# A change to a kernel

A Trainium2 kernel in raw Bass. Each change is traced through the code before it is run; then its result is given, and at the end why.

## The inputs

From the reference program:

~~~python
kernel_name = 'mk_dlrm_tower_d1_rec_r8_03b613'
~~~

The reference program's inputs, by name, type and shape:

~~~text
r_dense_proj: float32 [2048, 128]
ids: int32 [2048, 26]
tbl_0: float32 [12500, 128]
tbl_1: float32 [12500, 128]
tbl_2: float32 [125000, 128]
tbl_3: float32 [1000, 128]
tbl_4: float32 [12500, 128]
tbl_5: float32 [12500, 128]
tbl_6: float32 [12500, 128]
tbl_7: float32 [1250, 128]
tbl_8: float32 [12500, 128]
tbl_9: float32 [1250, 128]
tbl_10: float32 [1250, 128]
tbl_11: float32 [12500, 128]
tbl_12: float32 [1000, 128]
tbl_13: float32 [1000, 128]
tbl_14: float32 [1000, 128]
tbl_15: float32 [1250, 128]
tbl_16: float32 [1000, 128]
tbl_17: float32 [1000, 128]
tbl_18: float32 [1000, 128]
tbl_19: float32 [1000, 128]
tbl_20: float32 [1000, 128]
tbl_21: float32 [1250, 128]
tbl_22: float32 [1250, 128]
tbl_23: float32 [1250, 128]
tbl_24: float32 [12500, 128]
tbl_25: float32 [1250, 128]
W_top1: float32 [607, 512]
b_top1: float32 [512]
W_top2: float32 [512, 256]
b_top2: float32 [256]
W_top3: float32 [256, 1]
~~~

## The kernel

This version passes the check below.

~~~python
import concourse.bass as bass
from concourse import mybir
from contextlib import ExitStack
P = 128
TABLE_ROWS = [12500, 12500, 125000, 1000, 12500, 12500, 12500, 1250, 12500, 1250, 1250, 12500, 1000,
              1000, 1000, 1250, 1000, 1000, 1000, 1000, 1000, 1250, 1250, 1250, 12500, 1250]
BATCH, D, H1, H2 = 2048, 128, 512, 256
FEATURES = len(TABLE_ROWS)
VECS = FEATURES + 1
TILES = BATCH // P
PAIRS = TILES // 2
COLS = 2 * P
SELECTED = [4, 13, 14, 15, 17, 18, 19, 20]
SELECT_ROWS = 1000
CHUNKS = 8
SEL_P = SELECT_ROWS // CHUNKS
NSEL = len(SELECTED)
RAW_SLOTS = 6
BANKS_SEL = NSEL // 2
SEL_STEPS = BANKS_SEL * CHUNKS
GROUPS = [(1, 1, 3), (5, 1, 4), (9, 1, 4), (22, 1, 4), (16, 5, 3)]
NGROUPS = len(GROUPS)
SLOT_OF_GROUP = [sum(n for _, _, n in GROUPS[:g]) for g in range(NGROUPS)]
NGATHER = sum(n for _, _, n in GROUPS)
N_PER = VECS - 1
RECTANGLES = [[(0, 8, 11, 27)],
              [(8, 17, 17, 27), (0, 4, 4, 11), (0, 3, 1, 4)],
              [(17, 22, 22, 27), (8, 12, 12, 17), (4, 8, 8, 11), (4, 7, 5, 8), (8, 11, 9, 12),
               (12, 16, 13, 17), (17, 21, 18, 22), (22, 26, 23, 27)]]
PLACED = []
CHUNK_SIZES = []
for _k, _rectangles in enumerate(RECTANGLES):
    _row = 0
    for _n0, _n1, _m0, _m1 in _rectangles:
        PLACED.append((_k, _row, (_n0, _n1, _m0, _m1)))
        _row += (_n1 - _n0) * (_m1 - _m0)
    CHUNK_SIZES.append(_row)
NPAIRCHUNKS = len(CHUNK_SIZES)
PACKS = 16 * len(PLACED)
HC1, HC2 = H1 // P, H2 // P
GRAM_ROWS = 16
STEPS = ["select0", "group00", "select1", "group01", "select2", "hidden1_0", "group02", "select3", "hidden1_1",
         "group03", "group04", "hidden1_2", "products00", "hidden1_3", "products01", "group10", "hidden2_0",
         "group11", "hidden2_1", "group12", "group13", "group14", "out0", "out1", "products10", "products11"]
NEXT_ONEHOT = "hidden1_3"
MBANKS = 4
USES = []
for _step in STEPS:
    if _step.startswith("select"):
        USES += [f"table{2 * int(_step[-1]) + h}" for h in range(2)]
    elif _step[:5] not in ("group", "produ"):
        USES.append(_step)
MLP_USES = HC1 + HC2 + 2
TILE_USES = HC1 + HC2 + 1
def pair_row(n, m):
    return D + n * N_PER - n * (n - 1) // 2 + (m - n - 1)
def weight_rows():
    for k, row, (n0, n1, m0, m1) in PLACED:
        for n in range(n0, n1):
            m = max(m0, n + 1)
            yield k, row + (n - n0) * (m1 - m0) + (m - m0), pair_row(n, m), m1 - m
def dlrm_tower(nc, dense, ids, tables, w1, b1, w2, b2, w3, ids_scratch, out):
    f32, f32r, f16, i32 = mybir.dt.float32, mybir.dt.float32r, mybir.dt.float16, mybir.dt.int32
    ALU = mybir.AluOpType
    ACT = mybir.ActivationFunctionType
    ctx = ExitStack()
    with ctx:
        def sb(name, shape, dt=f32):
            return ctx.enter_context(nc.sbuf_tensor(name, shape, dt))
        def bank(name):
            return ctx.enter_context(nc.psum_tensor(name, [P, 512], f32))
        def sem(name):
            return ctx.enter_context(nc.semaphore(name))
        ident = sb("ident", [P, P])
        row_number_i = sb("row_number_i", [P, CHUNKS], i32)
        row_number = sb("row_number", [P, CHUNKS])
        ids_all = sb("ids_all", [P, TILES, FEATURES], i32)
        ids_sel = sb("ids_sel", [P, TILES, NSEL])
        ids_sel_t = sb("ids_sel_t", [TILES * NSEL, P], f16)
        ids_spread = sb("ids_spread", [P, 2, NSEL, P], f16)
        gather_ids = sb("gather_ids", [P, 2, FEATURES], i32)
        gathered = sb("gathered", [P, 2, NGATHER, D])
        dense_t = sb("dense_t", [P, BATCH])
        table_hi = sb("table_hi", [P, NSEL, CHUNKS * D], f32r)
        table_lo = sb("table_lo", [P, NSEL, CHUNKS * D], f32r)
        onehot = sb("onehot", [P, CHUNKS, 2, COLS], f32r)
        vecs = sb("vecs", [P, COLS, VECS])
        dense_rows = vecs[:, :, :].rearrange("p b n -> p (b n)")[:, 0:TILES * D].rearrange("p (t d) -> p t d", d=D)
        products_all = sb("products", [P, 2, N_PER, P])
        products = products_all[0:N_PER, :, :, :]
        table_raw = products_all[:, :, :, :].rearrange("p s m b -> p (s m b)")[:, 0:RAW_SLOTS * CHUNKS * D] \
            .rearrange("p (k d) -> p k d", k=RAW_SLOTS)
        packed = sb("packed", [P, NPAIRCHUNKS, COLS])
        w1_dense = sb("w1_dense", [P, H1])
        w1_tail = sb("w1_tail", [P, H1])
        w1_pairs = sb("w1_pairs", [P, NPAIRCHUNKS, H1])
        w2_sb = sb("w2_sb", [P, HC1, H2])
        small_rows = sb("small_rows", [HC1 + 2 * HC2, P])
        small = sb("small", [P, HC1 + 2 * HC2])
        hidden1 = sb("hidden1", [P, HC1, COLS])
        hidden2 = sb("hidden2", [P, HC2, COLS])
        y = sb("y", [P, TILES])
        bank_t = [bank(f"bank_t{k}") for k in range(2)]
        bank_g = [bank(f"bank_g{k}") for k in range(2)]
        bank_m = [bank(f"bank_m{k}") for k in range(MBANKS)]
        s_ident0, s_ident, s_iota, s_consts = sem("s_ident0"), sem("s_ident"), sem("s_iota"), sem("s_consts")
        s_ids, s_dense, s_small = sem("s_ids"), sem("s_dense"), sem("s_small")
        s_raw = [sem(f"s_raw{k}") for k in range(RAW_SLOTS)]
        s_w1d, s_w = sem("s_w1d"), sem("s_w")
        s_ids_f = sem("s_ids_f")
        s_ids_t, s_scratch = sem("s_ids_t"), sem("s_scratch")
        s_zero = sem("s_zero")
        s_setup = sem("s_setup")
        s_setup_act = sem("s_setup_act")
        s_hi, s_lo = sem("s_hi"), sem("s_lo")
        s_w1sum = sem("s_w1sum")
        s_refill = sem("s_refill")
        s_gids = sem("s_gids")
        s_gath = [[sem(f"s_gath{s}_{g}") for g in range(NGROUPS)] for s in range(2)]
        s_spread = sem("s_spread")
        s_onehot = sem("s_onehot")
        s_sel = sem("s_sel")
        s_t = sem("s_t")
        s_t_act, s_t_dve = sem("s_t_act"), sem("s_t_dve")
        s_g = sem("s_g")
        s_g_act, s_g_dve = sem("s_g_act"), sem("s_g_dve")
        s_pack = [sem(f"s_pack{s}") for s in range(2)]
        s_pack_last = [[sem(f"s_pack_last{s}_{k}") for k in range(NPAIRCHUNKS)] for s in range(2)]
        s_mlp = sem("s_mlp")
        s_m_act = sem("s_m_act")
        s_out = sem("s_out")
        block = ctx.enter_context(nc.Block())
        def use_of(i, what):
            if isinstance(i, int) and i == 0:
                return int(what[-1])
            return i * len(USES) + (USES.index(what) - MLP_USES)
        def bank_of(i, what):
            first = isinstance(i, int) and i == 0
            return bank_m[(int(what[-1]) if first else USES.index(what)) % MBANKS]
        LAST_USE = len(USES) * PAIRS - MLP_USES
        def cols_of(s):
            return slice(s * P, (s + 1) * P)
        @block.sync
        def _(sp):
            sp.dma_start(ids_all[:, :, :], ids.rearrange("(p t) f -> p t f", t=TILES)).then_inc(s_ids, 16)
            def load_table(k):
                src = tables[SELECTED[k] - 1].rearrange("(p c) d -> p (c d)", c=CHUNKS)
                if k >= RAW_SLOTS:
                    sp.wait_ge(s_hi, k - RAW_SLOTS + 1)
                    sp.wait_ge(s_lo, k - RAW_SLOTS + 1)
                lead = SEL_P // 16 * 16
                sp.dma_start(table_raw[0:lead, k % RAW_SLOTS, :], src[0:lead, :]).then_inc(s_raw[k % RAW_SLOTS], 16)
                sp.dma_start(table_raw[lead:SEL_P, k % RAW_SLOTS, :], src[lead:SEL_P, :]).then_inc(s_raw[k % RAW_SLOTS], 16)
            def load_spread(i):
                if isinstance(i, int):
                    src = ids_scratch[i * 2 * NSEL:(i + 1) * 2 * NSEL, :]
                else:
                    src = ids_scratch[bass.ds(i * (2 * NSEL), 2 * NSEL), :]
                sp.dma_start(ids_spread[:, :, :, :].rearrange("p s k b -> p (s k b)"),
                             src.rearrange("(a r) b -> a (r b)", a=1).to_broadcast([P, COLS * NSEL])) \
                    .then_inc(s_spread, 16)
            for k in range(2):
                load_table(k)
            sp.wait_ge(s_ids_t, 1)
            sp.dma_start(ids_scratch[:, :], ids_sel_t[:, :]).then_inc(s_scratch, 16)
            sp.wait_ge(s_scratch, 16)
            load_spread(0)
            for k in range(2, NSEL):
                load_table(k)
            sp.dma_start(w1_dense[:, :], w1[0:D, :]).then_inc(s_w1d, 16)
            sp.dma_start(w1_tail[:, :], w1[D + VECS * N_PER // 2:, :]).then_inc(s_w1d, 16)
            sp.dma_start(w2_sb[:, :, :], w2.rearrange("(k p) n -> p k n", p=P)).then_inc(s_w, 16)
            sp.wait_ge(s_zero, 1)
            for k, row, at, count in weight_rows():
                sp.dma_start(w1_pairs[row:row + count, k, :], w1[at:at + count, :]).then_inc(s_w, 16)
            def pack(i, s, first, last):
                t = i * 2 + s
                if not first and s == 0:
                    sp.wait_ge(s_mlp, i * MLP_USES + (HC1 - MLP_USES))
                sp.wait_ge(s_g_act, t * 2 + 2)
                sp.wait_ge(s_g_dve, t * 2 + 2)
                for k, row, (n0, n1, m0, m1) in PLACED:
                    sp.dma_start(packed[row:row + (n1 - n0) * (m1 - m0), k, cols_of(s)],
                                 products[n0:n1, s, m0 - 1:m1 - 1, :]) \
                        .then_inc(s_pack_last[s][k] if last else s_pack[s], 16)
            def iteration(i, first, last):
                if not last:
                    sp.wait_ge(s_onehot, i * SEL_STEPS + SEL_STEPS)
                    load_spread(i + 1)
                for s in range(2):
                    pack(i, s, first, last)
            iteration(0, True, False)
            with sp.Fori(1, PAIRS - 1) as i:
                iteration(i, False, False)
            iteration(PAIRS - 1, False, True)
            sp.wait_ge(s_m_act, LAST_USE + 2 * TILE_USES)
            sp.dma_start(out.rearrange("(p t) o -> p (t o)", t=TILES), y[:, :]).then_inc(s_out, 16)
            sp.wait_ge(s_out, 16)
        @block.gpsimd
        def _(pool):
            pool.memset(ident[:, :], 0.0).then_inc(s_ident0, 1)
            pool.iota(row_number_i[:, :], pattern=[[1, CHUNKS]], base=0, channel_multiplier=CHUNKS).then_inc(s_iota, 1)
            pool.wait_ge(s_ident0, 1)
            pool.affine_select(out=ident[:, :], in_=ident[:, :], compare_op=ALU.not_equal, fill=1.0,
                               base=0, pattern=[[-1, P]], channel_multiplier=1).then_inc(s_ident, 1)
            pool.wait_ge(s_ids, 16)
            pool.tensor_copy(gather_ids[:, 0, :], ids_all[:, 0, :]).then_inc(s_gids, 1)
            def gather_tile(i, s, first, last):
                t = i * 2 + s
                pool.wait_ge(s_gids, t + 1)
                for g, (n0, step, count) in enumerate(GROUPS):
                    if not first:
                        pool.wait_ge(s_t, t * NGROUPS + (g + 1 - 2 * NGROUPS))
                        pool.sem_inc(s_refill, 1)
                    for j in range(count):
                        f = n0 + j * step - 1
                        pool.indirect_dma_start(
                            out=gathered[:, s, SLOT_OF_GROUP[g] + j, :], out_offset=None, in_=tables[f][:, :],
                            in_offset=bass.IndirectOffsetOnAxis(ap=gather_ids[:, s, f:f + 1], axis=0),
                            bounds_check=TABLE_ROWS[f] - 1, oob_is_err=False).then_inc(s_gath[s][g], 16)
                    if g == 1 and not (last and s == 1):
                        if not (first and s == 0):
                            for h in range(NGROUPS):
                                pool.wait_ge(s_gath[1 - s][h], (i + s) * (16 * GROUPS[h][2]))
                        pool.wait_ge(s_ids, 16)
                        nxt = ids_all[:, t + 1, :] if first or last else \
                            ids_all[:, bass.ds(t + 1, 1), :].rearrange("p a f -> p (a f)")
                        pool.tensor_copy(gather_ids[:, 1 - s, :], nxt).then_inc(s_gids, 1)
            def gather_pair(i, first, last):
                for s in range(2):
                    gather_tile(i, s, first, last)
            gather_pair(0, True, False)
            with pool.Fori(1, PAIRS - 1) as i:
                gather_pair(i, False, False)
            gather_pair(PAIRS - 1, False, True)
        @block.tensor
        def _(pe):
            def setup_round(r, parts):
                if r >= 2:
                    pe.wait_ge(s_setup_act, r - 1)
                for dst, src, idn in parts:
                    last = nc.tensor.transpose(dst, src, idn)
                last.then_inc(s_setup, 1)
            pe.wait_ge(s_ident, 1)
            pe.wait_ge(s_ids_f, 1)
            setup_round(0, [(bank_t[0][:, 0:P], ids_sel[:, :, :].rearrange("p t k -> p (t k)"), ident[:, :])])
            pe.wait_ge(s_dense, 16)
            for r in range(1, 5):
                setup_round(r, [(bank_t[r % 2][:, q * P:(q + 1) * P], dense_rows[:, 4 * (r - 1) + q, :], ident[:, :])
                                for q in range(4)])
            pe.wait_ge(s_small, 48)
            ns = HC1 + 2 * HC2
            setup_round(5, [(bank_t[1][:, 0:ns], small_rows[:, :], ident[0:ns, 0:ns])])
            def select(i, q, first):
                for h in range(2):
                    if not first or 2 * q + h >= MBANKS:
                        pe.wait_ge(s_m_act, use_of(i, f"table{2 * q + h}") - (MBANKS - 1))
                if first:
                    pe.wait_ge(s_hi, 2 * q + 2)
                    pe.wait_ge(s_lo, 2 * q + 2)
                for c in range(CHUNKS):
                    pe.wait_ge(s_onehot, i * SEL_STEPS + (q * CHUNKS + c + 1))
                    for h in range(2):
                        for part in (table_hi, table_lo):
                            last = nc.tensor.matmul(bank_of(i, f"table{2 * q + h}")[:, 0:COLS],
                                                    part[0:SEL_P, 2 * q + h, c * D:(c + 1) * D],
                                                    onehot[0:SEL_P, c, h, :],
                                                    start=part is table_hi and c == 0,
                                                    stop=part is table_lo and c == CHUNKS - 1)
                    last.then_inc(s_sel, 1)
            def hidden1_part(c, dst, dense_cols, cols):
                nc.tensor.matmul(dst, w1_dense[:, c * P:(c + 1) * P], dense_cols, start=True, stop=False)
                for k, rows in enumerate(CHUNK_SIZES):
                    last = nc.tensor.matmul(dst, w1_pairs[0:rows, k, c * P:(c + 1) * P], packed[0:rows, k, cols],
                                            start=False, stop=k == NPAIRCHUNKS - 1)
                last.then_inc(s_mlp, 1)
            def hidden2_part(c, dst, cols, stored):
                for k in range(HC1):
                    if c == 0:
                        pe.wait_ge(s_m_act, stored(k))
                    last = nc.tensor.matmul(dst, w2_sb[:, k, c * P:(c + 1) * P], hidden1[:, k, cols],
                                            start=k == 0, stop=k == HC1 - 1)
                last.then_inc(s_mlp, 1)
            def out_part(s, dst):
                for k in range(HC2):
                    col = HC1 + HC2 + k
                    last = nc.tensor.matmul(dst, hidden2[:, k, cols_of(s)], small[:, col:col + 1],
                                            start=k == 0, stop=k == HC2 - 1)
                last.then_inc(s_mlp, 1)
            def tower_step(i, what):
                use = use_of(i, what)
                kind, c = what[:-1], int(what[-1])
                dst = bank_of(i, what)
                if what == "hidden1_0":
                    for s in range(2):
                        pe.wait_ge(s_pack[s], i * PACKS)
                if what == "out0":
                    pe.wait_ge(s_m_act, use_of(i, "hidden2_1") + 1)
                else:
                    pe.wait_ge(s_m_act, use - (MBANKS - 1))
                if kind == "hidden1_":
                    if isinstance(i, int):
                        dense_cols = dense_t[:, (i - 1) * COLS:i * COLS]
                    else:
                        dense_cols = dense_t[:, bass.ds(i * COLS - COLS, COLS)]
                    hidden1_part(c, dst[:, 0:COLS], dense_cols, slice(0, COLS))
                elif kind == "hidden2_":
                    hidden2_part(c, dst[:, 0:COLS], slice(0, COLS), lambda k: use_of(i, f"hidden1_{k}") + 1)
                else:
                    out_part(c, dst[:, 0:1])
            def last_tower(s):
                use = LAST_USE + s * TILE_USES
                t = TILES - 2 + s
                banks = [bank_m[(use + j) % MBANKS] for j in range(TILE_USES)]
                for c in range(HC1):
                    pe.wait_ge(s_m_act, use + c - (MBANKS - 1))
                    nc.tensor.matmul(banks[c][:, 0:P], w1_dense[:, c * P:(c + 1) * P],
                                     dense_t[:, t * P:(t + 1) * P], start=True, stop=False)
                for k, rows in enumerate(CHUNK_SIZES):
                    pe.wait_ge(s_pack_last[s][k], 16 * len(RECTANGLES[k]))
                    for c in range(HC1):
                        last = nc.tensor.matmul(banks[c][:, 0:P], w1_pairs[0:rows, k, c * P:(c + 1) * P],
                                                packed[0:rows, k, cols_of(s)], start=False,
                                                stop=k == NPAIRCHUNKS - 1)
                        if k == NPAIRCHUNKS - 1:
                            last.then_inc(s_mlp, 1)
                for c in range(HC2):
                    hidden2_part(c, banks[HC1 + c][:, 0:P], cols_of(s), lambda k: use + max(k, c) + 1)
                pe.wait_ge(s_m_act, use + HC1 + HC2)
                out_part(s, banks[HC1 + HC2][:, 0:1])
            def transpose_group(i, s, g, first):
                count = GROUPS[g][2]
                u = s * NGROUPS + g
                if first and u < 2:
                    pe.wait_ge(s_setup_act, 5 + u)
                else:
                    pe.wait_ge((s_t_act, s_t_dve)[u % 2], i * NGROUPS + u // 2)
                pe.wait_ge(s_gath[s][g], i * (16 * count) + 16 * count)
                for j in range(count):
                    last = nc.tensor.transpose(bank_t[u % 2][:, j * P:(j + 1) * P],
                                               gathered[:, s, SLOT_OF_GROUP[g] + j, :], ident[:, :])
                last.then_inc(s_t, 1)
            def multiply_half(i, s, h, first):
                if h == 0:
                    pe.wait_ge(s_t_act, i * NGROUPS + (3, 5)[s])
                    pe.wait_ge(s_t_dve, i * NGROUPS + (2, 5)[s])
                    if s == 0:
                        pe.wait_ge(s_m_act, use_of(i, f"table{NSEL - 1}") + 1)
                if not (first and s == 0):
                    pe.wait_ge(s_g_act, i * 4 + (2 * s + h - 1))
                    pe.wait_ge(s_g_dve, i * 4 + (2 * s + h - 1))
                for r in range(GRAM_ROWS):
                    for j in range(4):
                        b = s * P + h * 64 + j * GRAM_ROWS + r
                        last = nc.tensor.matmul(
                            bank_g[h][32 * j:32 * j + N_PER, r * N_PER:(r + 1) * N_PER],
                            vecs[:, b, 0:N_PER], vecs[:, b, 1:VECS], start=True, stop=True)
                last.then_inc(s_g, 1)
            def iteration(i, first, last):
                for step in STEPS:
                    if step.startswith("select"):
                        select(i, int(step[-1]), first)
                    elif step.startswith("group"):
                        transpose_group(i, int(step[-2]), int(step[-1]), first)
                    elif step.startswith("products"):
                        multiply_half(i, int(step[-2]), int(step[-1]), first)
                    elif not first:
                        tower_step(i, step)
            iteration(0, True, False)
            pe.wait_ge(s_w, 16 * (len(list(weight_rows())) + 1))
            pe.wait_ge(s_w1sum, 1)
            with pe.Fori(1, PAIRS - 1) as i:
                iteration(i, False, False)
            iteration(PAIRS - 1, False, True)
            last_tower(0)
            last_tower(1)
        @block.scalar
        def _(act):
            act.dma_start(dense_rows[:, :, :], dense.rearrange("(p t) d -> p t d", t=TILES)).then_inc(s_dense, 16)
            act.dma_start(small_rows[0:HC1, :], b1.rearrange("(c p) -> c p", p=P)).then_inc(s_small, 16)
            act.dma_start(small_rows[HC1:HC1 + HC2, :], b2.rearrange("(c p) -> c p", p=P)).then_inc(s_small, 16)
            act.dma_start(small_rows[HC1 + HC2:HC1 + 2 * HC2, :],
                          w3.rearrange("(c p) o -> c (p o)", p=P)).then_inc(s_small, 16)
            def store(dst, src):
                return nc.scalar.activation(dst, src, ACT.Copy)
            act.wait_ge(s_iota, 1)
            store(hidden1[:, 0, 0:1], row_number_i[:, 0:1])
            act.wait_ge(s_setup, 1)
            store(ids_sel_t[:, :], bank_t[0][:, 0:P]).then_inc(s_ids_t, 1)
            act.wait_ge(s_ids_t, 1)
            act.sem_inc(s_setup_act, 1)
            def split_hi(k):
                act.wait_ge(s_raw[k % RAW_SLOTS], 32 * (k // RAW_SLOTS + 1))
                store(table_hi[0:SEL_P, k, :], table_raw[0:SEL_P, k % RAW_SLOTS, :]).then_inc(s_hi, 1)
            def store_selected(i, q):
                act.wait_ge(s_sel, i * SEL_STEPS + (q + 1) * CHUNKS)
                for k in (2 * q, 2 * q + 1):
                    store(vecs[:, :, SELECTED[k]], bank_of(i, f"table{k}")[:, 0:COLS]).then_inc(s_m_act, 1)
            def relu(dst, src, col):
                nc.scalar.activation(dst, src, ACT.Relu, bias=small[:, col:col + 1]).then_inc(s_m_act, 1)
            def tower_step(i, what):
                c = int(what[-1])
                src = bank_of(i, what)
                at = [w for w in USES if not w.startswith("table")].index(what)
                act.wait_ge(s_mlp, i * MLP_USES + (at + 1 - MLP_USES))
                if what.startswith("hidden1"):
                    relu(hidden1[:, c, :], src[:, 0:COLS], c)
                elif what.startswith("hidden2"):
                    relu(hidden2[:, c, :], src[:, 0:COLS], HC1 + c)
                else:
                    dst = y[:, 2 * i - 2 + c:2 * i - 1 + c] if isinstance(i, int) else y[:, bass.ds(2 * i + (c - 2), 1)]
                    store(dst, src[:, 0:1]).then_inc(s_m_act, 1)
            def last_tower(s):
                use = LAST_USE + s * TILE_USES
                done = (PAIRS - 1) * MLP_USES + s * TILE_USES
                for c in range(HC1):
                    act.wait_ge(s_mlp, done + c + 1)
                    relu(hidden1[:, c, cols_of(s)], bank_m[(use + c) % MBANKS][:, 0:P], c)
                for c in range(HC2):
                    act.wait_ge(s_mlp, done + HC1 + c + 1)
                    relu(hidden2[:, c, cols_of(s)], bank_m[(use + HC1 + c) % MBANKS][:, 0:P], HC1 + c)
                act.wait_ge(s_mlp, done + TILE_USES)
                t = TILES - 2 + s
                store(y[:, t:t + 1], bank_m[(use + HC1 + HC2) % MBANKS][:, 0:1]).then_inc(s_m_act, 1)
            def store_group(i, s, g):
                u = s * NGROUPS + g
                n0, step, count = GROUPS[g]
                act.wait_ge(s_t, i * (2 * NGROUPS) + (u + 1))
                if g == 0:
                    store_dense(i, s)
                store(vecs[:, cols_of(s), n0:n0 + step * (count - 1) + 1:step].rearrange("p b n -> p n b"),
                      bank_t[0][:, 0:count * P].rearrange("p (n b) -> p n b", n=count)).then_inc(s_t_act, 1)
            def store_dense(i, s):
                if isinstance(i, int):
                    src = dense_t[:, (2 * i + s) * P:(2 * i + s + 1) * P]
                else:
                    src = dense_t[:, bass.ds(i * COLS + s * P, P)]
                store(vecs[:, cols_of(s), 0], src)
            def store_products(i, s, h, first):
                if not first and h == 0:
                    act.wait_ge(s_pack[s], i * PACKS)
                act.wait_ge(s_g, i * 4 + (2 * s + h + 1))
                for j in (0, 1):
                    b = h * 64 + j * GRAM_ROWS
                    last = store(products[:, s, :, b:b + GRAM_ROWS],
                                 bank_g[h][32 * j:32 * j + N_PER, 0:GRAM_ROWS * N_PER]
                                 .rearrange("p (r m) -> p m r", r=GRAM_ROWS))
                last.then_inc(s_g_act, 1)
            def iteration(i, first, last):
                for step in STEPS:
                    if step.startswith("select"):
                        q = int(step[-1])
                        if first and q + 2 < BANKS_SEL:
                            split_hi(2 * q + 4)
                            split_hi(2 * q + 5)
                        store_selected(i, q)
                    elif step.startswith("group"):
                        s, g = int(step[-2]), int(step[-1])
                        if (s * NGROUPS + g) % 2 == 0:
                            store_group(i, s, g)
                    elif step.startswith("products"):
                        store_products(i, int(step[-2]), int(step[-1]), first)
                    elif not first:
                        tower_step(i, step)
            split_hi(0)
            split_hi(1)
            for r in range(1, 5):
                act.wait_ge(s_setup, r + 1)
                store(dense_t[:, (r - 1) * 512:r * 512], bank_t[r % 2][:, :]).then_inc(s_setup_act, 1)
            act.wait_ge(s_setup, 6)
            store(small[:, :], bank_t[1][:, 0:HC1 + 2 * HC2]).then_inc(s_setup_act, 1)
            split_hi(2)
            split_hi(3)
            iteration(0, True, False)
            with act.Fori(1, PAIRS - 1) as i:
                iteration(i, False, False)
            iteration(PAIRS - 1, False, True)
            last_tower(0)
            last_tower(1)
        @block.vector
        def _(dve):
            dve.wait_ge(s_ids, 16)
            k = 0
            while k < NSEL:
                run = 1
                while k + run < NSEL and SELECTED[k + run] == SELECTED[k] + run:
                    run += 1
                last = nc.vector.tensor_copy(ids_sel[:, :, k:k + run],
                                             ids_all[:, :, SELECTED[k] - 1:SELECTED[k] - 1 + run])
                k += run
            last.then_inc(s_ids_f, 1)
            nc.vector.memset(w1_pairs[:, :, :], 0.0).then_inc(s_zero, 1)
            dve.wait_ge(s_iota, 1)
            nc.vector.tensor_copy(row_number[:, :], row_number_i[:, :]).then_inc(s_consts, 1)
            dve.wait_ge(s_consts, 1)
            def split_lo(k):
                dve.wait_ge(s_hi, k + 1)
                nc.vector.tensor_tensor(table_lo[0:SEL_P, k, :], table_raw[0:SEL_P, k % RAW_SLOTS, :],
                                        table_hi[0:SEL_P, k, :].bitcast(f32), ALU.subtract).then_inc(s_lo, 1)
            def build_onehot(i, q):
                dve.wait_ge(s_spread, i * 16 + 16)
                for c in range(CHUNKS):
                    if not (isinstance(i, int) and i == 0 and q == 0):
                        dve.wait_ge(s_sel, i * SEL_STEPS + ((q - 1) * CHUNKS + c + 1))
                    nc.vector.tensor_scalar(onehot[0:SEL_P, c, :, :].rearrange("p k (s b) -> p k s b", s=2),
                                            ids_spread[0:SEL_P, :, 2 * q:2 * q + 2, :].rearrange("p s k b -> p k s b"),
                                            row_number[0:SEL_P, c:c + 1], None, ALU.is_equal).then_inc(s_onehot, 1)
            def store_group(i, s, g):
                u = s * NGROUPS + g
                n0, step, count = GROUPS[g]
                dve.wait_ge(s_t, i * (2 * NGROUPS) + (u + 1))
                if g == 0:
                    if isinstance(i, int):
                        src = dense_t[:, (2 * i + s) * P:(2 * i + s + 1) * P]
                    else:
                        src = dense_t[:, bass.ds(i * COLS + s * P, P)]
                    nc.vector.tensor_copy(vecs[:, cols_of(s), 0], src)
                nc.vector.tensor_copy(
                    vecs[:, cols_of(s), n0:n0 + step * (count - 1) + 1:step].rearrange("p b n -> p n b"),
                    bank_t[1][:, 0:count * P].rearrange("p (n b) -> p n b", n=count)).then_inc(s_t_dve, 1)
            def store_products(i, s, h, first):
                if not first and h == 0:
                    dve.wait_ge(s_pack[s], i * PACKS)
                dve.wait_ge(s_g, i * 4 + (2 * s + h + 1))
                for j in (2, 3):
                    b = h * 64 + j * GRAM_ROWS
                    last = nc.vector.tensor_copy(products[:, s, :, b:b + GRAM_ROWS],
                                 bank_g[h][32 * j:32 * j + N_PER, 0:GRAM_ROWS * N_PER]
                                 .rearrange("p (r m) -> p m r", r=GRAM_ROWS))
                last.then_inc(s_g_dve, 1)
            def iteration(i, first, last):
                for step in STEPS:
                    if step.startswith("select"):
                        q = int(step[-1])
                        if q + 1 < BANKS_SEL:
                            if first:
                                split_lo(2 * q + 2)
                                split_lo(2 * q + 3)
                            build_onehot(i, q + 1)
                    elif step.startswith("group"):
                        s, g = int(step[-2]), int(step[-1])
                        if (s * NGROUPS + g) % 2 == 1:
                            store_group(i, s, g)
                    elif step.startswith("products"):
                        store_products(i, int(step[-2]), int(step[-1]), first)
                    elif step == NEXT_ONEHOT and not last:
                        build_onehot(i + 1, 0)
            for k in range(2):
                split_lo(k)
            build_onehot(0, 0)
            dve.wait_ge(s_setup_act, 5)
            iteration(0, True, False)
            dve.wait_ge(s_w1d, 32)
            nc.vector.tensor_tensor(w1_dense[:, :], w1_dense[:, :], w1_tail[:, :], ALU.add).then_inc(s_w1sum, 1)
            with dve.Fori(1, PAIRS - 1) as i:
                iteration(i, False, False)
            iteration(PAIRS - 1, False, True)
_INS = ['r_dense_proj', 'ids'] + [f'tbl_{f}' for f in range(FEATURES)] + ['W_top1', 'b_top1', 'W_top2', 'b_top2', 'W_top3']
def kernel(**inputs):
    import numpy as np
    from concourse import bacc
    from concourse.bass_utils import run_bass_kernel_spmd
    nc = bacc.Bacc("TRN2", target_bir_lowering=False, num_devices=1)
    arrays, aps = {}, {}
    for name in _INS:
        a = np.ascontiguousarray(inputs[name])
        arrays[f"in_{name}"] = a
        aps[name] = nc.dram_tensor(f"in_{name}", a.shape, mybir.dt.from_np(a.dtype), kind="ExternalInput").ap()
    out = nc.dram_tensor("out_y", (BATCH, 1), mybir.dt.float32, kind="ExternalOutput").ap()
    ids_scratch = nc.dram_tensor("ids_scratch", (TILES * NSEL, P), mybir.dt.float16, kind="Internal").ap()
    dlrm_tower(nc, aps['r_dense_proj'], aps['ids'], [aps[f'tbl_{f}'] for f in range(FEATURES)],
               aps['W_top1'], aps['b_top1'], aps['W_top2'], aps['b_top2'], aps['W_top3'], ids_scratch, out)
    r = run_bass_kernel_spmd(nc, [arrays], core_ids=[0])
    return r.results[0]["out_y"]
~~~

## The check

Each version is built for the chip and then run in the instruction-level simulator with its race detector on. The run must end, and the outputs must be finite and agree with the reference within bounds. A version can fail by a data race, a semaphore race, a deadlock, NaN or inf, wrong values, a read of memory that it has not written, or a refusal by the build. The simulator fills memory that was never written with NaN and refuses most reads of bytes that still belong to an earlier tile.

## Change 1, to the kernel above

~~~diff
--- before.py
+++ after.py
@@ -39,10 +39,11 @@
 PACKS = 16 * len(PLACED)
 HC1, HC2 = H1 // P, H2 // P
 GRAM_ROWS = 16
-STEPS = ["select0", "group00", "select1", "group01", "select2", "hidden1_0", "group02", "select3", "hidden1_1",
-         "group03", "group04", "hidden1_2", "products00", "hidden1_3", "products01", "group10", "hidden2_0",
-         "group11", "hidden2_1", "group12", "group13", "group14", "out0", "out1", "products10", "products11"]
-NEXT_ONEHOT = "hidden1_3"
+STEPS = ["select0", "group00", "select1", "group01", "select2", "group02", "hidden1_0", "select3", "group03",
+         "group04", "hidden1_1", "products00", "hidden1_2", "products01", "group10", "group11", "group12",
+         "group13", "group14", "hidden1_3", "products10", "hidden2_0", "products11", "hidden2_1", "out0", "out1"]
+NEXT_ONEHOT = "group12"
+SPREAD_AT = 25
 MBANKS = 4
 USES = []
 for _step in STEPS:
@@ -159,19 +160,21 @@
                 sp.dma_start(ids_spread[:, :, :, :].rearrange("p s k b -> p (s k b)"),
                              src.rearrange("(a r) b -> a (r b)", a=1).to_broadcast([P, COLS * NSEL])) \
                     .then_inc(s_spread, 16)
-            for k in range(2):
-                load_table(k)
+            load_table(0)
             sp.wait_ge(s_ids_t, 1)
             sp.dma_start(ids_scratch[:, :], ids_sel_t[:, :]).then_inc(s_scratch, 16)
             sp.wait_ge(s_scratch, 16)
             load_spread(0)
-            for k in range(2, NSEL):
+            for k in range(4, NSEL):
                 load_table(k)
             sp.dma_start(w1_dense[:, :], w1[0:D, :]).then_inc(s_w1d, 16)
             sp.dma_start(w1_tail[:, :], w1[D + VECS * N_PER // 2:, :]).then_inc(s_w1d, 16)
             sp.dma_start(w2_sb[:, :, :], w2.rearrange("(k p) n -> p k n", p=P)).then_inc(s_w, 16)
             sp.wait_ge(s_zero, 1)
-            for k, row, at, count in weight_rows():
+            for n, (k, row, at, count) in enumerate(weight_rows()):
+                if n == SPREAD_AT:
+                    sp.wait_ge(s_onehot, SEL_STEPS)
+                    load_spread(1)
                 sp.dma_start(w1_pairs[row:row + count, k, :], w1[at:at + count, :]).then_inc(s_w, 16)
             def pack(i, s, first, last):
                 t = i * 2 + s
@@ -184,7 +187,7 @@
                                  products[n0:n1, s, m0 - 1:m1 - 1, :]) \
                         .then_inc(s_pack_last[s][k] if last else s_pack[s], 16)
             def iteration(i, first, last):
-                if not last:
+                if not first and not last:
                     sp.wait_ge(s_onehot, i * SEL_STEPS + SEL_STEPS)
                     load_spread(i + 1)
                 for s in range(2):
@@ -376,7 +379,13 @@
             last_tower(1)
         @block.scalar
         def _(act):
-            act.dma_start(dense_rows[:, :, :], dense.rearrange("(p t) d -> p t d", t=TILES)).then_inc(s_dense, 16)
+            lead = SEL_P // 16 * 16
+            for k in range(1, 4):
+                src = tables[SELECTED[k] - 1].rearrange("(p c) d -> p (c d)", c=CHUNKS)
+                act.dma_start(table_raw[0:lead, k, :], src[0:lead, :]).then_inc(s_raw[k], 16)
+                act.dma_start(table_raw[lead:SEL_P, k, :], src[lead:SEL_P, :]).then_inc(s_raw[k], 16)
+                if k == 1:
+                    act.dma_start(dense_rows[:, :, :], dense.rearrange("(p t) d -> p t d", t=TILES)).then_inc(s_dense, 16)
             act.dma_start(small_rows[0:HC1, :], b1.rearrange("(c p) -> c p", p=P)).then_inc(s_small, 16)
             act.dma_start(small_rows[HC1:HC1 + HC2, :], b2.rearrange("(c p) -> c p", p=P)).then_inc(s_small, 16)
             act.dma_start(small_rows[HC1 + HC2:HC1 + 2 * HC2, :],
@@ -543,7 +552,7 @@
                             store_group(i, s, g)
                     elif step.startswith("products"):
                         store_products(i, int(step[-2]), int(step[-1]), first)
-                    elif step == NEXT_ONEHOT and not last:
+                    if step == NEXT_ONEHOT and not last:
                         build_onehot(i + 1, 0)
             for k in range(2):
                 split_lo(k)
~~~

### Trace

1. The hunks in order.
- `STEPS` is reordered. `NEXT_ONEHOT` becomes `"group12"`, and `SPREAD_AT = 25` is new. Touched: `USES`, `bank_m`, `s_mlp`, `s_m_act`, `s_g`, `s_t`.
- SP loads table 0, then the scratch, then spread 0, then tables 4..7. This touches `table_raw` and `s_raw`.
- `load_spread(1)` moves into the weight loop at n == 25 (`ids_spread`, `s_spread`, `s_onehot`).
- SP `iteration` skips its spread load for first.
- ACT issues tables 1, 2, 3 around the dense load (`table_raw` slots 1..3, `s_raw[1..3]`, `s_dense`).
- DVE: `elif step == NEXT_ONEHOT` becomes `if`.

2. Does `USES` change? The new non-group, non-product order is select0, select1, select2, hidden1_0, select3, hidden1_1, hidden1_2, hidden1_3, hidden2_0, hidden2_1, out0, out1. That gives table0..5 at 0..5, hidden1_0 at 6, table6 and table7 at 7 and 8, hidden1_1..3 at 9..11, hidden2 at 12 and 13, out at 14 and 15. The old list gives the same sixteen entries, so `bank_of`, `use_of` and `LAST_USE` = 16*8-8 = 120 keep their values. All 26 steps are present once.

3. Bank reuse on `bank_m`. PE waits `use - (MBANKS - 1)`. For i=1, hidden1_0 has use 16+6-8 = 14 and waits for 11. ACT has by then 8 stores from pair 0 and up to 6 from select0..2, which all precede hidden1_0 on ACT as well. Uses rise by one along both lists, so each wait names the store four uses back, which ACT meets earlier in its own list. No cycle arises here.

4. `hidden1` and `hidden2` across the new products placement. PE runs hidden1_3, products10, hidden2_0, products11, hidden2_1. hidden2_0 waits `use_of(i, "hidden1_3") + 1`, and ACT does that relu before products10, so ACT need not have reached products10. The relu of hidden2_0 waits its `s_mlp` count. out0 waits hidden2_1's store. The next pair's relu into `hidden1[:, 0]` waits a matmul issued after hidden2_1, and matmuls complete in program order. The buffers are safe.

5. `vecs` and the groups. products10 waits `s_t_act` ≥ 5i+5 and `s_t_dve` ≥ 5i+5. Units 0,2,4,6,8 are ACT and 1,3,5,7,9 are DVE, and all precede products10 in the new list. products00 waits 5i+3 and 5i+2, satisfied by units 0..4, which also precede it. Could the next pair overwrite `vecs` under products11? ACT's `store_selected(i+1, 0)` and DVE's group01 both follow that engine's `store_products(i,1,1)`, which waited `s_g` ≥ 4i+4. Closed by that wait, even though tower steps now sit in between.

6. `bank_t` and `bank_g`. Group order 0..9 is unchanged, so `i * NGROUPS + u // 2` still counts the earlier stores. Product order is unchanged, so `i*4 + (2s+h-1)` still names the store two halves back. The first trip waits `s_setup_act` 5 and 6, and ACT raises it to 6 in all.

7. `packed` against a later hidden1_3. SP `pack(i, 0)` waits `i * MLP_USES + (HC1 - MLP_USES)`: 4 for i=1, 12 for i=2, 52 for i=7. The `s_mlp` order is the same, so 4 still means hidden1_3 of pair 1, only later in time. Is there now a cycle? hidden1_3 precedes products10 on PE. products10's stores wait `s_pack[1]` ≥ i*PACKS, which comes from pair i-1. The pack of i-1 waits hidden1_3 and the products of i-1. Hence none. Pair i's hidden1_0 waits both `s_pack` at i*PACKS; for s=0 the next increments need hidden1_3 of pair i, and for s=1 they follow on SP. No foreign increment can meet that wait. ACT's and DVE's waits on `s_pack[s]` precede the `s_g_act`/`s_g_dve` values that the next pack needs.

8. Tables from two queues. Slots: SP fills 0 (k=0), 4, 5, then 0 (k=6) and 1 (k=7); ACT fills 1, 2, 3. Every table is loaded once. `s_raw[1]` gets 32 from ACT, then 32 from SP. Could SP's k=7 increments satisfy `split_hi(1)`'s wait for 32? SP waits `s_hi` ≥ 2 and `s_lo` ≥ 2 for k=7, and `s_hi` = 2 needs `split_hi(1)`, which had seen all 32. The Trainium skill, "DMA: Bandwidth & Descriptors", says only the full 16 per DMA means landed data; here the awaited 32 is the total of exactly the two DMAs. The overwrite of slot 1 is also after both readers, by the same waits. The operands are plain fp32 copies to 112 and 13 rows, which the ACT queue may issue.

9. Does ACT wait on something SP now issues later? `split_hi(0)` needs table 0, issued by SP before its `s_ids_t` wait. `s_ids_t` comes from ACT's store after `s_setup` 1, which needs only `ident` and `ids_sel`. Tables 4 and 5 need no slot wait. Table 6 needs splits of table 0, which depend on `s_raw[0]`. That path is open.

10. Aliases. `dense_rows` lies over `vecs`; its load is still ACT-issued before any wait, and PE waits `s_dense` 16. First `vecs` writes come after setup: ACT passed `s_setup` 6, and DVE passed `s_setup_act` 5. `table_raw` lies over `products_all`; products00 needs table7's store, which needs `s_lo` ≥ 8, so all raw readers are finished before any product store.

11. The moved `load_spread(1)`. `weight_rows()` yields 8 + (9+4+3) + (5+4+4+3+3+4+4+4) = 55 entries, so n == 25 is reached once. SP waits `s_onehot` ≥ 32. DVE reaches 32 by `build_onehot(0, 3)` at step select2, needing `s_sel` up to 24, thus select2 on PE, thus tables 0..5, groups 00 and 01 and ACT stores. PE reaches its `s_w` wait of 16*56 only after pair 0, and DVE its `s_w1d` wait after pair 0 too. No part of the chain needs the 30 weights still unissued.

12. Is spread 1 safe over `ids_spread`? The value 32 covers all four quarters' reads. All DVE waits for `s_spread` 16 are past, so the new increments cannot meet them. SP `iteration(0)` no longer loads it, iteration 1 waits 64 and loads 2, iteration 6 loads 7, and the last loads none. Total: 8 spreads, as DVE's `i*16+16` needs.

13. `build_onehot(i+1, 0)` at group12. Unit 7 is odd, so DVE takes `store_group` in the elif chain; the plain `if` then runs the build too. An `elif` would have skipped it; the printed `if` does not. `s_t_dve` was already raised, so group14 (waiting 5i+4) is free. The build waits `s_sel` ≥ (i+1)*32 - 8 + c + 1, which is select3 of pair i, earlier on PE. Its `s_spread` wait at pair i is fed by SP once `s_onehot` ≥ 32(i+1), preceded on SP only by pack(i-1), which needs products of i-1. For i=0 it is fed by step 11. The increments 32(i+1)+1.. match PE's next select0.

14. Names: `lead`, `src` and `k` in the ACT body shadow nothing that its helpers read as free variables, and `n` on SP is likewise local. The final towers see unchanged counts: `s_mlp` 56 before them and `s_m_act` 120.

15. Nothing found breaks an order or a value. The riskiest new access is the early `load_spread(1)` over `ids_spread`, closed by `sp.wait_ge(s_onehot, SEL_STEPS)`; next is slot 1 filled from two queues, closed by the `s_hi`/`s_lo` waits. The forecast is a pass.

Verdict before the run: it passes the check (chance of passing: 92 in 100).

### Result

The version passed the check.

## Why change 1 passed

A near version deadlocked:

~~~text
DeadlockException: Deadlock detected!
simulate(): machine quiescent with 16 timeline(s) still parked — deadlock:
  Core 0: PE waits for DVE, DVE waits for PE.
  The program has branches, so an instruction said to be still to come may never run.
  Core 0: PE is stuck at I-1268 (Matmult, kernel.py:268): s_onehot (Sem137) is 32 and must be >= 33. DVE I-2958 (TensorScalarPtr, kernel.py:514) would add 1, but DVE is stuck at it; 47 more instructions would add to it.
  Core 0: DVE is stuck at I-2958 (TensorScalarPtr, kernel.py:514): s_sel (Sem138) is 32 and must be >= 33. PE I-1271 (Matmult, kernel.py:268) would add 1, but comes 3 instructions after I-1268, where PE is stuck;
~~~

From that version to this one:

~~~diff
--- before.py
+++ after.py
@@ -553,5 +553,5 @@
                     elif step.startswith("products"):
                         store_products(i, int(step[-2]), int(step[-1]), first)
-                    elif step == NEXT_ONEHOT and not last:
+                    if step == NEXT_ONEHOT and not last:
                         build_onehot(i + 1, 0)
             for k in range(2):
~~~

The place most easily broken is the move of `NEXT_ONEHOT` to `"group12"`. DVE's dispatch tests `step.startswith("group")` in an earlier branch, so an `elif step == NEXT_ONEHOT` later in that chain can never be reached for this name. The passing version prints `if step == NEXT_ONEHOT and not last:`, so DVE runs `store_group` for unit 7 and then `build_onehot(i + 1, 0)`. With the old value `"hidden1_3"`, an `elif` was enough, because that name matches no earlier branch.

The near version differs only in that word. Pair 0 builds four quarters of 8 chunks, so `s_onehot` stops at 32. PE's `select(1, 0)` needs 33, as the message says at I-1268. DVE's next build is `build_onehot(1, 1)`, whose first wait on `s_sel` is for 32 + 0 + 1 = 33. The increment for that wait comes from PE's I-1271, behind the stuck I-1268. The message shows both ends of this cycle.

In the passing version the build at `group12` waits for `s_sel` of at most 32(i+1), which PE's `select3` of the same pair supplies before that group. Its spread is supplied by `load_spread(1)` for pair 0 and by SP's `iteration(i)` of the same pair after that. The deciding rule, that an `elif` is skipped once an earlier branch matches, comes from the code. The message confirms the effect.

The trace in hindsight. The forecast was right. Step 13 decided it: it placed `"group12"` in the elif chain, noted that an `elif` would be skipped, and checked the count 32(i+1)+1. The near run confirms this.

Step 13 has one false phrase: "preceded on SP only by pack(i-1), which needs products of i-1". For i=1, the weight loads from n == 25 on also precede it, and for i-1 ≥ 1 that pack also waits for `hidden1_3`, as step 7 says. Neither depends on the blocked build. Step 11's list is also short: at `select2` DVE runs `split_lo(6)` and `split_lo(7)` before `build_onehot(0, 3)`, so the early spread needs tables 6 and 7 as well as 0..5. SP issues both before the weights, so the conclusion holds.

The other counts recompute: 55 weight rows with 30 left at n == 25, `s_w` 16*56, 8 spreads, `s_mlp` 56, `LAST_USE` 120. The pass settles the doubts on slot 1, the early spread and `hidden1` in the simulator only; the chip is not run.

To carry over. When a step that triggers extra work is renamed or moved in a string-dispatched schedule, check whether its new name matches an earlier branch of the `if`/`elif` chain, then count the semaphore that the extra work feeds into the next iteration.
